# A change to a kernel

A Trainium2 kernel in Tile. Each change is traced through the code before it is run; then its result is given, and at the end why.

## The inputs

The reference program's inputs, by name, type and shape:

~~~text
x: float32 [4, 1024, 512]
ctx_1024: float32 [4, 1024, 512]
L0_xattn_Wq: float32 [512, 512]
L0_xattn_Wk: float32 [512, 512]
L0_xattn_Wv: float32 [512, 512]
L0_xattn_bv: float32 [512]
L0_xattn_Wo: float32 [512, 512]
L0_xattn_bo: float32 [512]
L0_ffn_controller: float32 [512, 32, 4]
L0_ffn_f1: float32 [512, 32, 4, 32]
L0_ffn_bias: float32 [32, 4, 32]
L0_ffn_f2: float32 [32, 4, 32, 512]
~~~

## The kernel

This version passes the check below.

~~~python
import math
from collections import deque
from contextlib import ExitStack
import concourse.bass as bass
import concourse.tile as tile
from concourse import mybir
from concourse.bass import ds, ts
from concourse.masks import make_identity
from concourse._compat import with_exitstack
F32 = mybir.dt.float32
BF16 = mybir.dt.bfloat16
AF = mybir.ActivationFunctionType
ALU = mybir.AluOpType
AX = mybir.AxisListType
PSUM = bass.MemoryType.PSUM
P = 128
EPS = 1e-5
NEG = -3.0e38
def layernorm_stats(nc, pool, x, n, eps_exp):
    stats = pool.tile([P, n, 6], F32, tag="ln_stats", name="ln_stats")
    mv = pool.tile([P, n, 2], F32, tag="ln_mv", name="ln_mv")
    rstd = pool.tile([P, n], F32, tag="ln_rstd", name="ln_rstd")
    for i in range(n):
        nc.vector.bn_stats(stats[:, i, :], x[:, i, :])
        nc.vector.bn_aggr(mv[:, i, :], stats[:, i, :])
    nc.vector.tensor_scalar_add(rstd, mv[:, :, 1], EPS)
    nc.gpsimd.tensor_tensor(rstd, rstd, eps_exp[:, :n], ALU.pow)
    return mv, rstd
@with_exitstack
def attention_phase(ctx: ExitStack, tc, consts, x, ctxT, wqT, wkT, wvT, bv, woT, bo, x2_dram):
    nc = tc.nc
    ident, ident16, mhalf = consts
    B, D, S = ctxT.shape
    HD = 32
    NC = D // P
    NT = S // P
    R = P // HD
    HS = 512
    scale = 1.0 / math.sqrt(HD)
    NU = B * NC
    wpool = ctx.enter_context(tc.tile_pool(name="attn_w", bufs=1))
    cpool = ctx.enter_context(tc.tile_pool(name="attn_ctx", bufs=3))
    kvpool = ctx.enter_context(tc.tile_pool(name="attn_kv", bufs=3))
    qpool = ctx.enter_context(tc.tile_pool(name="attn_q", bufs=2))
    ppool = ctx.enter_context(tc.tile_pool(name="attn_p", bufs=7))
    apool = ctx.enter_context(tc.tile_pool(name="attn_acc", bufs=3))
    spool = ctx.enter_context(tc.tile_pool(name="attn_small", bufs=2))
    opool = ctx.enter_context(tc.tile_pool(name="attn_out", bufs=2))
    ps_s = ctx.enter_context(tc.tile_pool(name="ps_s", bufs=3, space=PSUM))
    ps_av = ctx.enter_context(tc.tile_pool(name="ps_av", bufs=1, space=PSUM))
    ps_m = ctx.enter_context(tc.tile_pool(name="ps_m", bufs=1, space=PSUM))
    weights = {}
    def load_weight(key, src):
        w = wpool.tile([P, NC, D], F32, tag=f"w_{key}", name=f"w_{key}")
        nc.sync.dma_start(w, src.rearrange("(c p) n -> p c n", p=P))
        weights[key] = w
    cts, xnTs = {}, {}
    def load_ctx(b, half):
        ct = cpool.tile([P, NC, HS], F32, tag="ct", name=f"ct_{b}_{half}")
        nc.sync.dma_start(ct, ctxT[b, :, ts(half, HS)].rearrange("(c p) t -> p c t", p=P))
        cts[b, half] = ct
    x_t = x.rearrange("b (h t p) d -> b h p t d", p=P, t=4)
    def ln_steps(b):
        held = {}
        def begin(half):
            if half == 0:
                xnTs[b] = qpool.tile([P, NC, S], F32, tag="xnT", name=f"xnT_{b}", bufs=1)
            xt = qpool.tile([P, 4, D], F32, tag="xt", name=f"xt_{b}_{half}", bufs=1)
            nc.sync.dma_start(xt, x_t[b, half])
            held[half] = (xt, *layernorm_stats(nc, spool, xt, 4, mhalf))
        def step(t):
            half, i = divmod(t, 4)
            if i == 0:
                begin(half)
            xt, mv, rstd = held[half]
            xn = qpool.tile([P, D], F32, tag="xn", name=f"xn_{b}_{t}")
            nc.vector.tensor_scalar(
                xn, xt[:, i, :], mv[:, i, 0:1], rstd[:, i : i + 1], ALU.subtract, ALU.mult
            )
            px = ps_m.tile([P, NC, P], F32, tag="pm", name=f"px_{b}_{t}")
            for c in range(NC):
                nc.tensor.transpose(px[:, c, :], xn[:, ts(c, P)], ident)
            nc.scalar.copy(xnTs[b][:, :, ts(t, P)], px)
        return [lambda t=t: step(t) for t in range(NT)]
    ks, vs, qs = {}, {}, {}
    def kq_steps(u):
        b, hc = divmod(u, NC)
        def k_step(half):
            if half == 0:
                ks[u] = kvpool.tile([P, S], F32, tag="kT", name=f"kT_{u}")
            pk = ps_m.tile([P, HS], F32, tag="pm", name=f"pk_{u}_{half}")
            for c in range(NC):
                nc.tensor.matmul(
                    pk, lhsT=weights["k"][:, c, ts(hc, P)], rhs=cts[b, half][:, c, :],
                    start=(c == 0), stop=(c == NC - 1),
                )
                yield
            nc.scalar.copy(ks[u][:, ts(half, HS)], pk)
        def q_step(half):
            if half == 0:
                qs[u] = kvpool.tile([P, S], F32, tag="qT", name=f"qT_{u}")
            pq = ps_m.tile([P, HS], F32, tag="pm", name=f"pq_{u}_{half}")
            for c in range(NC):
                nc.tensor.matmul(
                    pq, lhsT=weights["q"][:, c, ts(hc, P)], rhs=xnTs[b][:, c, ts(half, HS)],
                    start=(c == 0), stop=(c == NC - 1),
                )
                yield
            nc.scalar.activation(qs[u][:, ts(half, HS)], pq, AF.Copy, scale=scale)
        return [q_step(0), k_step(0), q_step(1), k_step(1)]
    def v_steps(u):
        b, hc = divmod(u, NC)
        def v_step(half):
            if half == 0:
                vs[u] = kvpool.tile([P, NT, P], F32, tag="v", name=f"v_{u}", bufs=2)
            pv = ps_m.tile([P, 4, P], F32, tag="pm", name=f"pv_{u}_{half}")
            for t in range(4):
                for c in range(NC):
                    nc.tensor.matmul(
                        pv[:, t, :], lhsT=cts[b, half][:, c, ts(t, P)],
                        rhs=weights["v"][:, c, ts(hc, P)],
                        start=(c == 0), stop=(c == NC - 1),
                    )
                yield
            nc.vector.tensor_tensor(
                vs[u][:, ts(half, 4), :], pv,
                bv_sb[:, ts(hc, P)].unsqueeze(1).to_broadcast([P, 4, P]), ALU.add,
            )
        return [v_step(0), v_step(1)]
    atTs = {}
    def o_steps(b):
        def o_step(t):
            xt = opool.tile([P, D], F32, tag="xr", name=f"xr_{b}_{t}")
            nc.sync.dma_start(xt, x[b, ts(t, P), :])
            nc.gpsimd.tensor_tensor(xt, xt, bo_sb, ALU.add)
            po = ps_m.tile([P, D], F32, tag="pm", name=f"po_{b}_{t}")
            for c in range(NC):
                nc.tensor.matmul(
                    po, lhsT=atTs[b * NC + c][:, ts(t, P)], rhs=weights["o"][:, c, :],
                    start=(c == 0), stop=(c == NC - 1),
                )
                yield
            x2 = opool.tile([P, D], F32, tag="x2", name=f"x2_{b}_{t}")
            nc.vector.tensor_tensor(x2, po, xt, ALU.add)
            nc.gpsimd.dma_start(x2_dram[ds(b * S + t * P, P), :], x2)
        return [o_step(t) for t in range(NT)]
    masks = []
    for name, base in (("first", 0), ("strict", -1)):
        m = wpool.tile([P, P], BF16, tag=f"mask_{name}", name=f"mask_{name}")
        nc.gpsimd.memset(m, 0.0)
        nc.gpsimd.affine_select(
            out=m, in_=m, compare_op=ALU.is_ge, fill=NEG, base=base,
            pattern=[[-(P + 2), P]], channel_multiplier=P + 1,
        )
        masks.append(m)
    ones16 = wpool.tile([P, P], BF16, tag="ones16", name="ones16")
    nc.gpsimd.memset(ones16, 1.0)
    pick = wpool.tile([P, 4, HD], F32, tag="pick", name="pick")
    spread = wpool.tile([P, 4, P], F32, tag="spread", name="spread")
    nc.gpsimd.memset(pick, 0.0)
    for g in range(4):
        for m in range(g, HD, 4):
            nc.gpsimd.memset(pick[:, g, m : m + 1], 1.0)
        nc.vector.tensor_copy(
            spread[:, g, :].rearrange("p (r m) -> p r m", m=HD),
            ident.rearrange("p (r m) -> p r m", m=HD)[:, :, g : g + 1].to_broadcast([P, R, HD]),
        )
    mxs_tiles = []
    for n in range(2):
        m = wpool.tile([P, 4, R, HD], BF16, tag=f"mxs{n}", name=f"mxs{n}")
        nc.vector.memset(m, 0.0)
        mxs_tiles.append(m)
    nms, mxTs = {}, {}
    pieces = [(i, c0, min(HS, (i + 1) * P - c0)) for i in range(NT) for c0 in range(0, (i + 1) * P, HS)]
    def score_piece(u, k):
        i, c0, n = pieces[k]
        kT, qT = ks[u], qs[u]
        half = i // 4
        if (u, half) not in nms:
            nms[u, half] = spool.tile([P, 2, 4, R], F32, tag=f"nm{half}", name=f"nm_{u}_{half}")
        nm = nms[u, half]
        scs = [
            ps_s.tile([P, 2, HS], F32, tag="sc", name=f"sc_{u}_{k}_{g}") for g in range(2)
        ]
        diag = c0 + n == (i + 1) * P
        for r in range(R):
            rr = ds(r * HD, HD)
            nc.tensor.matmul(
                scs[r // 2][:, r % 2, :n], lhsT=qT[rr, ts(i, P)], rhs=kT[rr, ds(c0, n)],
                start=True, stop=not diag,
            )
        if diag:
            for r in range(R):
                nc.tensor.matmul(
                    scs[r // 2][:, r % 2, ds(n - P, P)], lhsT=ident16,
                    rhs=masks[0 if i == 0 else 1], start=False, stop=True,
                )
        for g in range(2):
            nc.vector.tensor_reduce(
                nm[:, c0 // HS, i % 4, ts(g, 2)], scs[g][:, :, :n], AX.X, ALU.max, negate=True
            )
    def split_maxima(u, half):
        nm = nms.pop((u, half))
        if half == 1:
            nc.vector.tensor_tensor(nm[:, 0], nm[:, 0], nm[:, 1], ALU.min)
        mxs = mxs_tiles[half]
        n = nm[:, 0]
        nc.vector.tensor_copy(mxs[:, :, :, 0], n)
        rest = spool.tile([P, 4, R], F32, tag="rest", name=f"rest_{u}_{half}")
        nc.vector.tensor_tensor(rest, n, mxs[:, :, :, 0], ALU.subtract)
        nc.vector.tensor_copy(mxs[:, :, :, 1], rest)
        nc.vector.tensor_tensor(rest, rest, mxs[:, :, :, 1], ALU.subtract)
        nc.vector.tensor_copy(mxs[:, :, :, 2], rest)
        pt = ps_m.tile([P, 4, P], BF16, tag="pm", name=f"pmx_{u}_{half}")
        for i in range(4):
            nc.tensor.transpose(pt[:, i, :], mxs[:, i].rearrange("p r m -> p (r m)"), ident16)
        mxT = spool.tile([P, HS], BF16, tag=f"mxT{half}", name=f"mxT_{u}_{half}")
        nc.vector.tensor_copy(mxT, pt.rearrange("p i q -> p (i q)"))
        mxTs[u, half] = mxT
    blocks = [(h, j) for h in range(2) for j in range(4 * (h + 1))]
    prs, accs, avs = {}, {}, {}
    def first_query(h, j):
        return max(0, j - 4 * h) * P
    def key_block(u, k):
        h, j = blocks[k]
        kT, qT, mxT = ks[u], qs[u], mxTs[u, h]
        q0 = first_query(h, j)
        n = HS - q0
        scs = [
            ps_s.tile([P, 2, HS], F32, tag="sc", name=f"st_{u}_{k}_{g}") for g in range(2)
        ]
        for r in range(R):
            rr = ds(r * HD, HD)
            nc.tensor.matmul(
                scs[r // 2][:, r % 2, :n], lhsT=kT[rr, ts(j, P)],
                rhs=qT[rr, ds(h * HS + q0, n)], start=True, stop=False,
            )
        for r in range(R):
            rr = ds(r * HD, HD)
            nc.tensor.matmul(
                scs[r // 2][:, r % 2, :n], lhsT=ones16[rr, :], rhs=mxT[rr, ds(q0, n)],
                start=False, stop=True,
            )
        prs[u, k] = []
        for g in range(2):
            pr = ppool.tile([P, 2, HS], F32, tag="pr", name=f"pr_{u}_{k}_{g}")
            nc.scalar.activation(pr[:, :, :n], scs[g][:, :, :n], AF.Exp)
            if j >= 4 * h:
                d = pr[:, :, :P]
                nc.gpsimd.affine_select(
                    out=d, in_=d, compare_op=ALU.is_ge, fill=0.0, base=0 if j == 0 else -1,
                    pattern=[[0, 2], [P + 1, P]], channel_multiplier=-(P + 2),
                )
            prs[u, k].append(pr)
        for g, engine in ((0, nc.vector), (1, nc.gpsimd)):
            pr = prs[u, k][g]
            if j == 1:
                acc = apool.tile([P, 2, HS], F32, tag="acc", name=f"acc_{u}_{h}_{g}")
                accs[u, h, g] = acc
                before = prs[u, k - 1][g]
                if q0:
                    engine.tensor_copy(acc[:, :, :q0], before[:, :, :q0])
                engine.tensor_tensor(acc[:, :, q0:], before[:, :, q0:], pr[:, :, :n], ALU.add)
            elif j > 1:
                acc = accs[u, h, g][:, :, q0:]
                engine.tensor_tensor(acc, acc, pr[:, :, :n], ALU.add)
    def weigh_values(u, k):
        h, j = blocks[k]
        q0 = first_query(h, j)
        last = 4 * (h + 1) - 1
        if j == 0:
            avs[u, h] = ps_av.tile([P, HS], F32, tag="av", name=f"av_{u}_{h}")
        pr = prs[u, k]
        for r in range(R):
            rr = ds(r * HD, HD)
            nc.tensor.matmul(
                avs[u, h][rr, q0:], lhsT=vs[u][:, j, rr], rhs=pr[r // 2][:, r % 2, : HS - q0],
                start=(j == 0), stop=(j == last),
            )
        if j == last:
            raw = opool.tile([P, HS], F32, tag="raw", name=f"raw_{u}_{h}")
            nc.scalar.copy(raw, avs.pop((u, h)))
            avs[u, h] = raw
        if k:
            prs.pop((u, k - 1), None)
    def normalize(u, h):
        pd = ps_m.tile([P, P], F32, tag="pm", name=f"pd_{u}_{h}")
        for g in range(4):
            for r in range(R):
                nc.tensor.matmul(
                    pd[ds(r * HD, HD), :], lhsT=pick[:, g, :],
                    rhs=accs[u, h, r // 2][:, r % 2, ts(g, P)],
                    start=(g == 0), stop=(g == 3),
                )
        rd = spool.tile([P, P], F32, tag="rd", name=f"rd_{u}_{h}")
        nc.vector.reciprocal(rd, pd)
        yield True
        pb = ps_m.tile([P, 4, P], F32, tag="pm", name=f"pb_{u}_{h}")
        for g in range(4):
            nc.tensor.matmul(pb[:, g, :], lhsT=spread[:, g, :], rhs=rd, start=True, stop=True)
        if h == 0:
            atTs[u] = opool.tile([P, S], F32, tag="atT", name=f"atT_{u}", bufs=5)
        nc.vector.tensor_tensor(
            atTs[u][:, ts(h, HS)], avs.pop((u, h)), pb.rearrange("p g q -> p (g q)"), ALU.mult
        )
    fill, due = deque(), deque()
    def run(steps):
        for step in steps:
            if callable(step):
                step()
            else:
                for _ in step:
                    pass
    def some(count):
        if due and next(due[0], None) is None:
            due.popleft()
        while count > 0 and fill:
            step = fill[0]
            if callable(step):
                fill.popleft()()
                count -= 1
            else:
                try:
                    next(step)
                    count -= 1
                except StopIteration:
                    fill.popleft()
    load_weight("q", wqT)
    ln0 = ln_steps(0)
    run(ln0[:1])
    load_ctx(0, 0)
    load_weight("k", wkT)
    load_ctx(0, 1)
    load_weight("v", wvT)
    bv_sb = wpool.tile([P, D], F32, tag="bv", name="bv_sb")
    nc.sync.dma_start(bv_sb, bv.partition_broadcast(P))
    bo_sb = wpool.tile([P, D], F32, tag="bo", name="bo_sb")
    nc.sync.dma_start(bo_sb, bo.partition_broadcast(P))
    load_weight("o", woT)
    run(ln0[1:])
    run(kq_steps(0))
    STEPS = len(blocks)
    LAG = 2
    pending = deque()
    for u in range(-1, NU):
        b, hc = divmod(u, NC)
        todo = []
        if u >= 0:
            if hc == 0 and b > 0:
                todo += o_steps(b - 1)
        if u + 1 < NU:
            todo += v_steps(u + 1)
        if u + 2 < NU:
            todo += kq_steps(u + 2)
        if hc == 1 and b + 1 < B and u >= 0:
            todo += ln_steps(b + 1)
            load_ctx(b + 1, 0)
        if hc == 2 and b + 1 < B and u >= 0:
            load_ctx(b + 1, 1)
        fill.extend(todo)
        weight = sum(1 if callable(t) else 4 for t in todo)
        given = 0
        for k in range(STEPS):
            if u + 1 < NU:
                score_piece(u + 1, k)
                if k == 4:
                    split_maxima(u + 1, 0)
            share = weight * (k + 1) // STEPS - given
            some(share)
            given += share
            if u >= 0:
                if k == 1 and (u, 1) not in mxTs:
                    split_maxima(u, 1)
                key_block(u, k)
            if len(pending) > LAG - 1:
                pending.popleft()()
            if u >= 0:
                def after(u=u, k=k):
                    weigh_values(u, k)
                    h, j = blocks[k]
                    if j == 4 * (h + 1) - 1:
                        due.append(normalize(u, h))
                pending.append(after)
        run(fill)
        fill.clear()
    while pending:
        pending.popleft()()
    while due:
        some(0)
    run(o_steps(B - 1))
@with_exitstack
def ffn_phase(ctx: ExitStack, tc, consts, x2_dram, ctrl, f1, biasT, f2, tie, out, y_dram):
    nc = tc.nc
    ident, _, mhalf = consts
    N, D = x2_dram.shape
    ES, F, T = 128, 32, 32
    G = N // T
    NT = N // P
    NC = D // P
    NQ = ES // 4
    GH = G // 2
    keep = ctx.enter_context(tc.tile_pool(name="ffn_keep", bufs=1))
    permT = keep.tile([ES, N], F32, tag="permT", name="permT")
    inner = keep.tile([P, NQ, G], F32, tag="inner", name="inner")
    bias_sb = keep.tile([P, NQ], F32, tag="bias", name="bias_sb")
    nc.sync.dma_start(bias_sb, biasT)
    with ExitStack() as first:
        rows = first.enter_context(tc.tile_pool(name="ffn_rows", bufs=1))
        xn = rows.tile([P, NT, D], F32, tag="xn2", name="xn2")
        perm = rows.tile([P, NT, ES], F32, tag="perm", name="perm")
        with ExitStack() as routing:
            rpool = routing.enter_context(tc.tile_pool(name="ffn_route", bufs=2))
            rw = routing.enter_context(tc.tile_pool(name="ffn_route_w", bufs=1))
            ps_x = routing.enter_context(tc.tile_pool(name="ps_x", bufs=3, space=PSUM))
            ps_l = routing.enter_context(tc.tile_pool(name="ps_l", bufs=2, space=PSUM))
            ctrl_sb = rw.tile([P, NC, ES], F32, tag="ctrl", name="ctrl_sb")
            nc.sync.dma_start(ctrl_sb, ctrl.rearrange("(c p) e -> p c e", p=P))
            tie_sb = rw.tile([P, T], F32, tag="tie", name="tie_sb")
            nc.sync.dma_start(tie_sb, tie)
            NB = 4
            for q in range(NT // NB):
                xt = rpool.tile([P, NB, D], F32, tag="xt", name=f"xt2_{q}")
                nc.sync.dma_start(
                    xt, x2_dram[ts(q, NB * P), :].rearrange("(t p) d -> p t d", p=P)
                )
                mv, rstd = layernorm_stats(nc, rpool, xt, NB, mhalf)
                xnT = rpool.tile([P, NC, NB * P], F32, tag="xnT", name=f"xnT2_{q}")
                for i in range(NB):
                    t = q * NB + i
                    nc.vector.tensor_scalar(
                        xn[:, t, :], xt[:, i, :], mv[:, i, 0:1], rstd[:, i : i + 1],
                        ALU.subtract, ALU.mult,
                    )
                    px = ps_x.tile([P, NC, P], F32, tag="px", name=f"px2_{t}")
                    for c in range(NC):
                        nc.tensor.transpose(px[:, c, :], xn[:, t, ts(c, P)], ident)
                    nc.scalar.copy(xnT[:, :, ts(i, P)], px)
                pl = ps_l.tile([ES, NB * P], F32, tag="pl", name=f"pl_{q}")
                for c in range(NC):
                    nc.tensor.matmul(
                        pl, lhsT=ctrl_sb[:, c, :], rhs=xnT[:, c, :],
                        start=(c == 0), stop=(c == NC - 1),
                    )
                ng = NB * P // T
                lg = rpool.tile([ES, ng, T], F32, tag="lg", name=f"lg_{q}")
                nc.vector.tensor_tensor(
                    lg, pl.rearrange("e (g t) -> e g t", t=T),
                    tie_sb.unsqueeze(1).to_broadcast([ES, ng, T]), ALU.add,
                )
                mx = rpool.tile([ES, ng], F32, tag="mx", name=f"mx_{q}")
                nc.vector.tensor_reduce(mx, lg, AX.X, ALU.max)
                nc.vector.tensor_tensor(
                    permT[:, ts(q, NB * P)].rearrange("e (g t) -> e g t", t=T), lg,
                    mx.unsqueeze(2).to_broadcast([ES, ng, T]), ALU.is_equal,
                )
                pp = ps_x.tile([P, NB, ES], F32, tag="px", name=f"pp_{q}")
                for i in range(NB):
                    nc.tensor.transpose(pp[:, i, :], permT[:, ts(q * NB + i, P)], ident)
                nc.scalar.copy(perm[:, ts(q, NB), :], pp)
        dpool = first.enter_context(tc.tile_pool(name="ffn_disp", bufs=2))
        f1pool = first.enter_context(tc.tile_pool(name="ffn_f1", bufs=4))
        ps_d = first.enter_context(tc.tile_pool(name="ps_d", bufs=4, space=PSUM))
        ps_i = first.enter_context(tc.tile_pool(name="ps_i", bufs=4, space=PSUM))
        TH = NT // 2
        QB = NQ // 4
        for half in range(2):
            pis = [
                ps_i.tile([P, QB, GH], F32, tag="pi", name=f"pi_{half}_{k}") for k in range(4)
            ]
            for c in range(NC):
                f1s = []
                for k in range(4):
                    f1k = f1pool.tile([P, QB * P], F32, tag="f1", name=f"f1_{half}_{c}_{k}")
                    nc.sync.dma_start(f1k, f1[ts(c, P), ts(k, QB * P)])
                    f1s.append(f1k)
                disp = dpool.tile([P, ES, GH], F32, tag="disp", name=f"disp_{half}_{c}")
                disp_v = disp.rearrange("p e (t r) -> p r t e", r=4)
                for tb in range(TH // 4):
                    pds = [
                        ps_d.tile([P, 4, ES], F32, tag="pd", name=f"pd_{half}_{c}_{tb}_{r}")
                        for r in range(4)
                    ]
                    for i in range(4):
                        t = half * TH + tb * 4 + i
                        for r in range(4):
                            nc.tensor.matmul(
                                pds[r][:, i, :],
                                lhsT=xn[ts(r, T), t, ts(c, P)],
                                rhs=perm[ts(r, T), t, :],
                                start=True, stop=True,
                            )
                    for r in range(4):
                        dst = disp_v[:, r, ts(tb, 4), :]
                        if r % 2 == 0:
                            nc.vector.tensor_copy(dst, pds[r])
                        else:
                            nc.scalar.copy(dst, pds[r])
                for k in range(4):
                    for q in range(QB):
                        for j in range(4):
                            es = (k * QB + q) * 4 + j
                            nc.tensor.matmul(
                                pis[k][ts(j, F), q, :],
                                lhsT=f1s[k][:, ds((q * 4 + j) * F, F)],
                                rhs=disp[:, es, :],
                                start=(c == 0 and q == 0), stop=(c == NC - 1),
                                skip_group_check=True,
                            )
            for k in range(4):
                for q in range(QB):
                    nq = k * QB + q
                    nc.scalar.activation(
                        inner[:, nq, ts(half, GH)], pis[k][:, q, :], AF.Relu,
                        bias=bias_sb[:, nq : nq + 1],
                    )
    with ExitStack() as second:
        f2pool = second.enter_context(tc.tile_pool(name="ffn_f2", bufs=2))
        ypool = second.enter_context(tc.tile_pool(name="ffn_y", bufs=3))
        gpool = second.enter_context(tc.tile_pool(name="ffn_g", bufs=4))
        xpool = second.enter_context(tc.tile_pool(name="ffn_x", bufs=3))
        ps_y = second.enter_context(tc.tile_pool(name="ps_y", bufs=6, space=PSUM))
        ps_o = second.enter_context(tc.tile_pool(name="ps_o", bufs=2, space=PSUM))
        for qb in range(NQ // 8):
            f2b = f2pool.tile([P, 8, D], F32, tag="f2", name=f"f2_{qb}")
            nc.sync.dma_start(f2b, f2[ts(qb, 8 * P), :].rearrange("(q p) d -> p q d", p=P))
            for qi in range(8):
                q = qb * 8 + qi
                y = ypool.tile([G, 4, D], F32, tag="y", name=f"y_{q}")
                for j in range(4):
                    py = ps_y.tile([G, D], F32, tag="py", name=f"py_{q}_{j}")
                    nc.tensor.matmul(
                        py, lhsT=inner[ts(j, F), q, :], rhs=f2b[ts(j, F), qi, :],
                        start=True, stop=True,
                    )
                    if j % 2 == 0:
                        nc.vector.tensor_copy(y[:, j, :], py)
                    else:
                        nc.scalar.copy(y[:, j, :], py)
                nc.gpsimd.dma_start(y_dram[:, ts(q, 4), :], y)
        for t in range(NT):
            yg = gpool.tile([ES, 4, D], F32, tag="yg", name=f"yg_{t}")
            nc.sync.dma_start(yg, y_dram[ts(t, 4), :, :].rearrange("g e d -> e g d"))
            xt = xpool.tile([P, D], F32, tag="xr", name=f"xr_{t}")
            nc.sync.dma_start(xt, x2_dram[ts(t, P), :])
            po = ps_o.tile([P, D], F32, tag="po", name=f"po2_{t}")
            for r in range(4):
                nc.tensor.matmul(
                    po[ts(r, T), :], lhsT=permT[:, ds(t * P + r * T, T)], rhs=yg[:, r, :],
                    start=True, stop=True,
                )
            ot = xpool.tile([P, D], F32, tag="ot", name=f"ot_{t}")
            nc.vector.tensor_tensor(ot, po, xt, ALU.add)
            nc.gpsimd.dma_start(out[ts(t, P), :], ot)
@with_exitstack
def xattn_ffn(ctx: ExitStack, tc, x, ctxT, wqT, wkT, wvT, bv, woT, bo, ctrl, f1, biasT, f2, tie, out):
    nc = tc.nc
    B, S, D = x.shape
    N = B * S
    cpool = ctx.enter_context(tc.tile_pool(name="consts", bufs=1))
    dram = ctx.enter_context(tc.tile_pool(name="scratch", bufs=1, space=bass.MemoryType.DRAM))
    ident = cpool.tile([P, P], F32, tag="ident", name="ident")
    make_identity(nc, ident)
    ident16 = cpool.tile([P, P], BF16, tag="ident16", name="ident16")
    nc.vector.tensor_copy(ident16, ident)
    mhalf = cpool.tile([P, 4], F32, tag="mhalf", name="mhalf")
    nc.gpsimd.memset(mhalf, -0.5)
    consts = (ident, ident16, mhalf)
    x2_dram = dram.tile([N, D], F32, tag="x2d", name="x2_dram")
    y_dram = dram.tile([N // 32, 128, D], F32, tag="yd", name="y_dram")
    attention_phase(tc, consts, x, ctxT, wqT, wkT, wvT, bv, woT, bo, x2_dram)
    ffn_phase(tc, consts, x2_dram, ctrl, f1, biasT, f2, tie, out, y_dram)
def kernel(**inputs):
    import numpy as np
    import concourse.bacc as bacc
    from concourse.bass_utils import run_bass_kernel_spmd
    a = {k.replace("L0_", ""): np.asarray(v) for k, v in inputs.items()}
    B, S, D = a["x"].shape
    tie = np.arange(32, dtype=np.float32) * (np.float32(1e-6) / np.float32(31))
    arrays = {
        "x": a["x"],
        "ctxT": a["ctx_1024"].transpose(0, 2, 1),
        "wqT": a["xattn_Wq"].T,
        "wkT": a["xattn_Wk"].T,
        "wvT": a["xattn_Wv"].T,
        "bv": a["xattn_bv"],
        "woT": a["xattn_Wo"].T,
        "bo": a["xattn_bo"],
        "ctrl": a["ffn_controller"].reshape(D, 128),
        "f1": a["ffn_f1"].reshape(D, 4096),
        "biasT": a["ffn_bias"].reshape(32, 128).T,
        "f2": a["ffn_f2"].reshape(4096, D),
        "tie": np.broadcast_to(tie, (128, 32)),
    }
    arrays = {f"in_{k}_dram": np.ascontiguousarray(v) for k, v in arrays.items()}
    nc = bacc.Bacc("TRN2", target_bir_lowering=False, num_devices=1)
    args = [
        nc.dram_tensor(k, v.shape, mybir.dt.from_np(v.dtype), kind="ExternalInput").ap()
        for k, v in arrays.items()
    ]
    out = nc.dram_tensor("out_dram", (B * S, D), F32, kind="ExternalOutput").ap()
    with tile.TileContext(nc) as tc:
        xattn_ffn(tc, *args, out)
    r = run_bass_kernel_spmd(nc, [arrays], core_ids=[0])
    return r.results[0]["out_dram"].reshape(B, S, D)
~~~

## The check

Each version is built for the chip and then run in the instruction-level simulator with its race detector on. The run must end, and the outputs must be finite and agree with the reference within bounds. A version can fail by a data race, a semaphore race, a deadlock, NaN or inf, wrong values, a read of memory that it has not written, or a refusal by the build. The simulator fills memory that was never written with NaN and refuses most reads of bytes that still belong to an earlier tile. Tile gives a tile its slot at its first write; tiles of one tag take their slots in the order in which the code first writes them, while other ready work may be reordered; a deadlock over slots is found when the kernel is built. The race detector takes semaphore waits and drains, with what follows from them, as order. Queue order serves between TensorE's matmuls and transposes, except in the row-tile case below; on another engine it does not order a compute instruction's write after an earlier compute instruction's read, whatever the distance. It also counts as data races, when nothing orders them, two engines on one PSUM bank and 32-partition quadrant, reads included; two matmuls from different row tiles of one tiling mode into one bank and quadrant; and two Pool instructions in which different Q7 cores both read or both write the same 16 partitions, the cores being counted from each operand's start partition. A wait on an engine's compute instruction covers its earlier compute instructions. Most reads of SBUF or PSUM bytes last written under another tensor's name are refused, padding included.

## Change 1, to the kernel above

~~~diff
--- before.py
+++ after.py
@@ -38,12 +38,17 @@
     HS = 512
     scale = 1.0 / math.sqrt(HD)
     NU = B * NC
+    LARGE, SMALL, TURN = 0.86, 0.11, 0.09
+    now, dve, act, bank = [0.0], [0.0], [0.0], [0.0]
+    def given(engine, cost):
+        engine[0] = max(engine[0], now[0] + 0.2) + cost
+        return engine[0]
     wpool = ctx.enter_context(tc.tile_pool(name="attn_w", bufs=1))
     cpool = ctx.enter_context(tc.tile_pool(name="attn_ctx", bufs=3))
     kvpool = ctx.enter_context(tc.tile_pool(name="attn_kv", bufs=3))
     qpool = ctx.enter_context(tc.tile_pool(name="attn_q", bufs=2))
     ppool = ctx.enter_context(tc.tile_pool(name="attn_p", bufs=7))
-    apool = ctx.enter_context(tc.tile_pool(name="attn_acc", bufs=3))
+    apool = ctx.enter_context(tc.tile_pool(name="attn_acc", bufs=4))
     spool = ctx.enter_context(tc.tile_pool(name="attn_small", bufs=2))
     opool = ctx.enter_context(tc.tile_pool(name="attn_out", bufs=2))
     ps_s = ctx.enter_context(tc.tile_pool(name="ps_s", bufs=3, space=PSUM))
@@ -59,29 +64,39 @@
         ct = cpool.tile([P, NC, HS], F32, tag="ct", name=f"ct_{b}_{half}")
         nc.sync.dma_start(ct, ctxT[b, :, ts(half, HS)].rearrange("(c p) t -> p c t", p=P))
         cts[b, half] = ct
+    def load_step(b, half):
+        load_ctx(b, half)
+        return
+        yield
     x_t = x.rearrange("b (h t p) d -> b h p t d", p=P, t=4)
     def ln_steps(b):
-        held = {}
-        def begin(half):
+        held, ready = {}, {}
+        def load(half):
             if half == 0:
                 xnTs[b] = qpool.tile([P, NC, S], F32, tag="xnT", name=f"xnT_{b}", bufs=1)
             xt = qpool.tile([P, 4, D], F32, tag="xt", name=f"xt_{b}_{half}", bufs=1)
             nc.sync.dma_start(xt, x_t[b, half])
-            held[half] = (xt, *layernorm_stats(nc, spool, xt, 4, mhalf))
-        def step(t):
+            held[half] = xt
+        def center(t):
             half, i = divmod(t, 4)
             if i == 0:
-                begin(half)
+                held[half] = (held[half], *layernorm_stats(nc, spool, held[half], 4, mhalf))
             xt, mv, rstd = held[half]
             xn = qpool.tile([P, D], F32, tag="xn", name=f"xn_{b}_{t}")
             nc.vector.tensor_scalar(
                 xn, xt[:, i, :], mv[:, i, 0:1], rstd[:, i : i + 1], ALU.subtract, ALU.mult
             )
+            ready[t] = xn
+        def step(t):
+            if t % 4 < 3:
+                center(t + 1)
+            xn = ready.pop(t)
             px = ps_m.tile([P, NC, P], F32, tag="pm", name=f"px_{b}_{t}")
             for c in range(NC):
                 nc.tensor.transpose(px[:, c, :], xn[:, ts(c, P)], ident)
+            yield 4 * SMALL, act, 0.6
             nc.scalar.copy(xnTs[b][:, :, ts(t, P)], px)
-        return [lambda t=t: step(t) for t in range(NT)]
+        return load, center, step
     ks, vs, qs = {}, {}, {}
     def kq_steps(u):
         b, hc = divmod(u, NC)
@@ -94,7 +109,7 @@
                     pk, lhsT=weights["k"][:, c, ts(hc, P)], rhs=cts[b, half][:, c, :],
                     start=(c == 0), stop=(c == NC - 1),
                 )
-                yield
+                yield (LARGE,) if c < NC - 1 else (LARGE, act, 0.6)
             nc.scalar.copy(ks[u][:, ts(half, HS)], pk)
         def q_step(half):
             if half == 0:
@@ -105,9 +120,9 @@
                     pq, lhsT=weights["q"][:, c, ts(hc, P)], rhs=xnTs[b][:, c, ts(half, HS)],
                     start=(c == 0), stop=(c == NC - 1),
                 )
-                yield
+                yield (LARGE,) if c < NC - 1 else (LARGE, act, 0.6)
             nc.scalar.activation(qs[u][:, ts(half, HS)], pq, AF.Copy, scale=scale)
-        return [q_step(0), k_step(0), q_step(1), k_step(1)]
+        return [q_step(0), q_step(1)], [k_step(0), k_step(1)]
     def v_steps(u):
         b, hc = divmod(u, NC)
         def v_step(half):
@@ -121,29 +136,34 @@
                         rhs=weights["v"][:, c, ts(hc, P)],
                         start=(c == 0), stop=(c == NC - 1),
                     )
-                yield
+                yield (LARGE,) if t < 3 else (LARGE, dve, 0.7)
             nc.vector.tensor_tensor(
                 vs[u][:, ts(half, 4), :], pv,
                 bv_sb[:, ts(hc, P)].unsqueeze(1).to_broadcast([P, 4, P]), ALU.add,
             )
         return [v_step(0), v_step(1)]
     atTs = {}
-    def o_steps(b):
-        def o_step(t):
-            xt = opool.tile([P, D], F32, tag="xr", name=f"xr_{b}_{t}")
-            nc.sync.dma_start(xt, x[b, ts(t, P), :])
-            nc.gpsimd.tensor_tensor(xt, xt, bo_sb, ALU.add)
-            po = ps_m.tile([P, D], F32, tag="pm", name=f"po_{b}_{t}")
-            for c in range(NC):
-                nc.tensor.matmul(
-                    po, lhsT=atTs[b * NC + c][:, ts(t, P)], rhs=weights["o"][:, c, :],
-                    start=(c == 0), stop=(c == NC - 1),
-                )
-                yield
-            x2 = opool.tile([P, D], F32, tag="x2", name=f"x2_{b}_{t}")
-            nc.vector.tensor_tensor(x2, po, xt, ALU.add)
-            nc.gpsimd.dma_start(x2_dram[ds(b * S + t * P, P), :], x2)
-        return [o_step(t) for t in range(NT)]
+    residuals = {}
+    def load_residual(b, t):
+        xt = opool.tile([P, D], F32, tag="xr", name=f"xr_{b}_{t}", bufs=3)
+        nc.sync.dma_start(xt, x[b, ts(t, P), :])
+        nc.gpsimd.tensor_tensor(xt, xt, bo_sb, ALU.add)
+        residuals[b, t] = xt
+    def o_step(b, t, pool=ps_m, tag="pm", ahead=None):
+        if (b, t) not in residuals:
+            load_residual(b, t)
+        if ahead:
+            load_residual(*ahead)
+        po = pool.tile([P, D], F32, tag=tag, name=f"po_{b}_{t}")
+        for c in range(NC):
+            nc.tensor.matmul(
+                po, lhsT=atTs[b * NC + c][:, ts(t, P)], rhs=weights["o"][:, c, :],
+                start=(c == 0), stop=(c == NC - 1),
+            )
+            yield (LARGE,) if c < NC - 1 else (LARGE, dve, 0.7)
+        xt = residuals.pop((b, t))
+        nc.vector.tensor_tensor(xt, po, xt, ALU.add)
+        nc.gpsimd.dma_start(x2_dram[ds(b * S + t * P, P), :], xt)
     masks = []
     for name, base in (("first", 0), ("strict", -1)):
         m = wpool.tile([P, P], BF16, tag=f"mask_{name}", name=f"mask_{name}")
@@ -195,6 +215,8 @@
                     scs[r // 2][:, r % 2, ds(n - P, P)], lhsT=ident16,
                     rhs=masks[0 if i == 0 else 1], start=False, stop=True,
                 )
+        now[0] += LARGE * n / HS + TURN + (0.3 if diag else 0.0)
+        given(dve, 2 * (0.15 + 2.1e-3 * n))
         for g in range(2):
             nc.vector.tensor_reduce(
                 nm[:, c0 // HS, i % 4, ts(g, 2)], scs[g][:, :, :n], AX.X, ALU.max, negate=True
@@ -211,9 +233,12 @@
         nc.vector.tensor_copy(mxs[:, :, :, 1], rest)
         nc.vector.tensor_tensor(rest, rest, mxs[:, :, :, 1], ALU.subtract)
         nc.vector.tensor_copy(mxs[:, :, :, 2], rest)
+        given(dve, 1.0)
+        yield None
         pt = ps_m.tile([P, 4, P], BF16, tag="pm", name=f"pmx_{u}_{half}")
         for i in range(4):
             nc.tensor.transpose(pt[:, i, :], mxs[:, i].rearrange("p r m -> p (r m)"), ident16)
+        yield 0.3, dve, 0.4
         mxT = spool.tile([P, HS], BF16, tag=f"mxT{half}", name=f"mxT_{u}_{half}")
         nc.vector.tensor_copy(mxT, pt.rearrange("p i q -> p (i q)"))
         mxTs[u, half] = mxT
@@ -241,6 +266,8 @@
                 scs[r // 2][:, r % 2, :n], lhsT=ones16[rr, :], rhs=mxT[rr, ds(q0, n)],
                 start=False, stop=True,
             )
+        now[0] += (LARGE * 1.25) * n / HS + TURN
+        given(act, 2 * (0.2 + 1.8e-3 * n))
         prs[u, k] = []
         for g in range(2):
             pr = ppool.tile([P, 2, HS], F32, tag="pr", name=f"pr_{u}_{k}_{g}")
@@ -252,18 +279,23 @@
                     pattern=[[0, 2], [P + 1, P]], channel_multiplier=-(P + 2),
                 )
             prs[u, k].append(pr)
-        for g, engine in ((0, nc.vector), (1, nc.gpsimd)):
-            pr = prs[u, k][g]
-            if j == 1:
-                acc = apool.tile([P, 2, HS], F32, tag="acc", name=f"acc_{u}_{h}_{g}")
-                accs[u, h, g] = acc
-                before = prs[u, k - 1][g]
-                if q0:
-                    engine.tensor_copy(acc[:, :, :q0], before[:, :, :q0])
-                engine.tensor_tensor(acc[:, :, q0:], before[:, :, q0:], pr[:, :, :n], ALU.add)
-            elif j > 1:
-                acc = accs[u, h, g][:, :, q0:]
-                engine.tensor_tensor(acc, acc, pr[:, :, :n], ALU.add)
+    def add_sums(u, k, g, engine):
+        h, j = blocks[k]
+        q0 = first_query(h, j)
+        n = HS - q0
+        pr = prs[u, k][g]
+        if j == 1:
+            acc = apool.tile([P, 2, HS], F32, tag="acc", name=f"acc_{u}_{h}_{g}")
+            accs[u, h, g] = acc
+            before = prs[u, k - 1][g]
+            if q0:
+                engine.tensor_copy(acc[:, :, :q0], before[:, :, :q0])
+            engine.tensor_tensor(acc[:, :, q0:], before[:, :, q0:], pr[:, :, :n], ALU.add)
+        elif j > 1:
+            acc = accs[u, h, g][:, :, q0:]
+            engine.tensor_tensor(acc, acc, pr[:, :, :n], ALU.add)
+        if engine is nc.vector and j:
+            given(dve, 0.1 + 2.2e-3 * n)
     def weigh_values(u, k):
         h, j = blocks[k]
         q0 = first_query(h, j)
@@ -277,7 +309,9 @@
                 avs[u, h][rr, q0:], lhsT=vs[u][:, j, rr], rhs=pr[r // 2][:, r % 2, : HS - q0],
                 start=(j == 0), stop=(j == last),
             )
+        now[0] += LARGE * (HS - q0) / HS + TURN
         if j == last:
+            given(act, 0.6)
             raw = opool.tile([P, HS], F32, tag="raw", name=f"raw_{u}_{h}")
             nc.scalar.copy(raw, avs.pop((u, h)))
             avs[u, h] = raw
@@ -292,44 +326,74 @@
                     rhs=accs[u, h, r // 2][:, r % 2, ts(g, P)],
                     start=(g == 0), stop=(g == 3),
                 )
+        yield 0.9, dve, 1.0
         rd = spool.tile([P, P], F32, tag="rd", name=f"rd_{u}_{h}")
         nc.vector.reciprocal(rd, pd)
-        yield True
+        yield None
         pb = ps_m.tile([P, 4, P], F32, tag="pm", name=f"pb_{u}_{h}")
         for g in range(4):
             nc.tensor.matmul(pb[:, g, :], lhsT=spread[:, g, :], rhs=rd, start=True, stop=True)
+        yield 4 * 2 * SMALL, dve, 0.7
         if h == 0:
-            atTs[u] = opool.tile([P, S], F32, tag="atT", name=f"atT_{u}", bufs=5)
+            atTs[u] = opool.tile([P, S], F32, tag="atT", name=f"atT_{u}", bufs=7)
         nc.vector.tensor_tensor(
             atTs[u][:, ts(h, HS)], avs.pop((u, h)), pb.rearrange("p g q -> p (g q)"), ALU.mult
         )
-    fill, due = deque(), deque()
-    def run(steps):
-        for step in steps:
-            if callable(step):
-                step()
-            else:
-                for _ in step:
-                    pass
-    def some(count):
-        if due and next(due[0], None) is None:
-            due.popleft()
-        while count > 0 and fill:
-            step = fill[0]
-            if callable(step):
-                fill.popleft()()
-                count -= 1
-            else:
-                try:
-                    next(step)
-                    count -= 1
-                except StopIteration:
-                    fill.popleft()
+    fill, soon = deque(), deque()
+    open_step, owed = [None], [0.0]
+    def run(step):
+        for part in step:
+            if part:
+                now[0] += part[0]
+    def advance(step):
+        part = next(step, None)
+        if part is None:
+            return False
+        now[0] += part[0]
+        owed[0] -= part[0]
+        if len(part) == 1:
+            return True
+        bank[0] = given(part[1], part[2])
+        more = next(step, "end")
+        if more is None:
+            soon.append((now[0] + 1.5, step))
+        return False
+    def choose(force):
+        for i in range(len(soon)):
+            if soon[i][0] <= now[0] or (force and not fill):
+                step = soon[i][1]
+                del soon[i]
+                return step
+        return fill.popleft() if fill else None
+    def slot(credit):
+        owed[0] += credit
+        while owed[0] > 0:
+            if open_step[0] is None:
+                if now[0] < bank[0]:
+                    return
+                open_step[0] = choose(False)
+                if open_step[0] is None:
+                    return
+            if not advance(open_step[0]):
+                open_step[0] = None
+    def one_part():
+        if open_step[0] is None:
+            open_step[0] = choose(True)
+        if not advance(open_step[0]):
+            open_step[0] = None
+    def begin(step, wait):
+        next(step)
+        soon.append((now[0] + wait, step))
     load_weight("q", wqT)
-    ln0 = ln_steps(0)
-    run(ln0[:1])
+    ln_load, ln_center, ln_step = ln_steps(0)
+    ln_load(0)
+    ln_center(0)
     load_ctx(0, 0)
     load_weight("k", wkT)
+    for t in range(4):
+        run(ln_step(t))
+    ln_load(1)
+    ln_center(4)
     load_ctx(0, 1)
     load_weight("v", wvT)
     bv_sb = wpool.tile([P, D], F32, tag="bv", name="bv_sb")
@@ -337,57 +401,84 @@
     bo_sb = wpool.tile([P, D], F32, tag="bo", name="bo_sb")
     nc.sync.dma_start(bo_sb, bo.partition_broadcast(P))
     load_weight("o", woT)
-    run(ln0[1:])
-    run(kq_steps(0))
+    for t in range(4, NT):
+        run(ln_step(t))
+    for steps in kq_steps(0):
+        for step in steps:
+            run(step)
+    def o_todo(b, t0, t1):
+        return [o_step(b, t, ahead=(b, t + 1) if t + 1 < NT else None) for t in range(t0, t1)]
     STEPS = len(blocks)
     LAG = 2
-    pending = deque()
+    pending, sums = deque(), deque()
+    next_ln = None
     for u in range(-1, NU):
         b, hc = divmod(u, NC)
-        todo = []
-        if u >= 0:
-            if hc == 0 and b > 0:
-                todo += o_steps(b - 1)
-        if u + 1 < NU:
-            todo += v_steps(u + 1)
-        if u + 2 < NU:
-            todo += kq_steps(u + 2)
-        if hc == 1 and b + 1 < B and u >= 0:
-            todo += ln_steps(b + 1)
+        q_todo, k_todo = kq_steps(u + 2) if u + 2 < NU else ([], [])
+        v_todo = v_steps(u + 1) if u + 1 < NU else []
+        more = 0 <= b < B - 1
+        rows = []
+        if b > 0:
+            if hc == 0:
+                load_residual(b - 1, 0)
+            ends = (4, 6, 8, 8) if more else (2, 3, 5, 8)
+            rows = o_todo(b - 1, ends[hc - 1] if hc else 0, ends[hc])
+        norm = []
+        if more and hc == 1:
+            next_ln = ln_steps(b + 1)
+            next_ln[0](0)
+            next_ln[1](0)
+            norm = [next_ln[2](t) for t in range(4)]
             load_ctx(b + 1, 0)
-        if hc == 2 and b + 1 < B and u >= 0:
-            load_ctx(b + 1, 1)
-        fill.extend(todo)
-        weight = sum(1 if callable(t) else 4 for t in todo)
-        given = 0
+        elif more and hc == 2:
+            next_ln[0](1)
+            next_ln[1](4)
+            norm = [next_ln[2](t) for t in range(4, NT)]
+        if more and hc == 2:
+            fill.extend(v_todo + [load_step(b + 1, 1)] + norm + q_todo + k_todo + rows)
+        else:
+            fill.extend(q_todo + v_todo + k_todo + norm + rows)
+        total = 4 * LARGE * (len(fill) - len(norm)) + 4 * SMALL * len(norm) + 4.0
+        owed[0] = 0.0
         for k in range(STEPS):
             if u + 1 < NU:
                 score_piece(u + 1, k)
                 if k == 4:
-                    split_maxima(u + 1, 0)
-            share = weight * (k + 1) // STEPS - given
-            some(share)
-            given += share
+                    begin(split_maxima(u + 1, 0), 3.0)
+                if k == STEPS - 1:
+                    begin(split_maxima(u + 1, 1), 3.0)
+            slot(total / (2 * STEPS))
             if u >= 0:
-                if k == 1 and (u, 1) not in mxTs:
-                    split_maxima(u, 1)
+                h, j = blocks[k]
+                while (u, h) not in mxTs:
+                    one_part()
                 key_block(u, k)
-            if len(pending) > LAG - 1:
+            if sums:
+                sums.popleft()()
+            if len(pending) == LAG or (pending and u < 0):
                 pending.popleft()()
             if u >= 0:
-                def after(u=u, k=k):
+                def add(u=u, k=k):
+                    add_sums(u, k, 0, nc.vector)
+                def weigh(u=u, k=k):
                     weigh_values(u, k)
                     h, j = blocks[k]
                     if j == 4 * (h + 1) - 1:
-                        due.append(normalize(u, h))
-                pending.append(after)
-        run(fill)
-        fill.clear()
+                        soon.append((now[0], normalize(u, h)))
+                add_sums(u, k, 1, nc.gpsimd)
+                sums.append(add)
+                pending.append(weigh)
+            slot(total / (2 * STEPS))
+        while fill or open_step[0]:
+            one_part()
+    while sums:
+        sums.popleft()()
     while pending:
         pending.popleft()()
-    while due:
-        some(0)
-    run(o_steps(B - 1))
+    while soon or open_step[0]:
+        one_part()
+    for t in range(NT):
+        run(o_step(B - 1, t, ps_s, "sc", (B - 1, t + 1) if t + 1 < NT else None))
 @with_exitstack
 def ffn_phase(ctx: ExitStack, tc, consts, x2_dram, ctrl, f1, biasT, f2, tie, out, y_dram):
     nc = tc.nc
@@ -567,7 +658,8 @@
     consts = (ident, ident16, mhalf)
     x2_dram = dram.tile([N, D], F32, tag="x2d", name="x2_dram")
     y_dram = dram.tile([N // 32, 128, D], F32, tag="yd", name="y_dram")
-    attention_phase(tc, consts, x, ctxT, wqT, wkT, wvT, bv, woT, bo, x2_dram)
+    with tc.manual_schedule(engines={mybir.EngineType.PE}):
+        attention_phase(tc, consts, x, ctxT, wqT, wkT, wvT, bv, woT, bo, x2_dram)
     ffn_phase(tc, consts, x2_dram, ctrl, f1, biasT, f2, tie, out, y_dram)
 def kernel(**inputs):
     import numpy as np
~~~

### Trace

**Step 1. Hunks in order.**
- Cost numbers and `given`: Python floats only.
- `attn_acc` goes from 3 to 4 slots.
- `load_step` wraps `load_ctx` as a generator.
- `ln_steps` is split into load, center and step; it touches tags xt, xn, xnT and pm.
- `kq_steps`, `v_steps`: yields carry costs; q and k lists are separate.
- `o_step`: residual tile loaded ahead, tag xr at 3 slots, tag x2 removed, sum written in place.
- `split_maxima` becomes a generator and `normalize`, already one, gets new yields, around the one pm bank.
- `add_sums` leaves `key_block`; the DVE half is delayed.
- atT goes from 5 to 7 slots.
- A new driver: `fill`, `soon`, `open_step`, `owed`.
- The last o rows use `ps_s` tag sc.
- `tc.manual_schedule(engines={PE})` wraps the attention phase.

**Step 2. Shapes.** `ends = (4, 6, 8, 8)` is indexed by `hc` below NC, and only entry 3 of `(2, 3, 5, 8)` completes the last set of rows. So NC = 4, D = 512. `blocks` with two halves of HS = 512 gives S = 1024, NT = 8. One `po` of [P, 512] F32 fills one 2 KiB bank, which agrees.

**Step 3. The generator protocol.** Does `advance` ever lose a step? For `load_step`, `next` gives None after the DMA is emitted, and False closes the step. For `k_step`, three one-element yields return True, the fourth has three elements, then `next(step, "end")` emits the copy and returns "end". For `normalize`, the first part is `0.9, dve, 1.0`, the next call emits the reciprocal and yields None, so the step goes to `soon`; its second visit allocates `pb` and ends. `begin(split_maxima)` stops at `yield None` before `pt`. So a pm tile is always evacuated in the same step that opened it, before another pm tile opens.

**Step 4. pr slots.** Does delaying the DVE sum and the weighing overrun 7 slots? At `key_block(u, k)` the queue `pending` holds k−2 and k−1, four tiles; the new pair makes six. `sums` holds only k−1, whose `before` is k−2 when j = 1. Six is below 7, and `weigh_values(k-2)` is emitted before `key_block(k+1)`. This closes for first, middle and last k.

**Step 5. kT, qT and acc.** At iteration u, kT of u, u+1 and u+2 are live: three of three slots. kT of u−1 was last read by `key_block(u-1, 11)`, emitted before. For acc, halves (u,0) and (u,1) take four slots; the pair of (u+1,0) needs (u,0) read by its `pd` matmuls. `normalize(u,0)` joins `soon` when weigh j = 3 is emitted, at k = 5, and `choose` takes it before `fill`, well before iteration u+1.

**Step 6. In-place o_step.** `nc.vector.tensor_tensor(xt, po, xt, ALU.add)` has one PSUM input and an SBUF output with the same addresses; that operand mix meets the rule of at most one PSUM input. The outgoing DMA reads `xt`, and the third slot lets the next residual load ahead. For the tail, tag sc has [P, 2, HS] slots; `po` of [P, D] F32 fits in one.

**Step 7. Fixed PE order against v slots.** With `more and hc == 2`, `v_todo` comes first. v has two slots, so the DVE write of v(u+1) needs `weigh_values(u-1, 11)`, which is emitted in iteration u at k = 1. The credit per slot is about 36.7/24 = 1.53. Before that pop three slots have run, 4.6 in all, and a v step costs 3.44. Could a second pm tile be written on PE before the weighing? `if now[0] < bank[0]: return` and any step waiting in `soon` come in between, and the order depends on the float sums. A slot deadlock is conceivable here and is not settled by these numbers.

**Step 8. Is there room in SBUF?** Four tags change, so the total is formed in bytes per partition.
- consts: 512 + 256 + 16 = 784.
- attn_w: four weights of 4·512·4 = 8192 give 32768; masks 512, ones16 256, bv and bo 4096, pick 512, spread 2048, mxs 2048. Sum 42240.
- attn_ctx: 3 · 8192 = 24576.
- attn_kv: kT 12288, qT 12288, v 8192. Sum 32768.
- attn_q: xnT 16384, xt 8192, xn 4096. Sum 28672.
- attn_p: 7 · 4096 = 28672.
- attn_acc: 4 · 4096 = 16384.
- attn_small: (96 + 32 + 16 + 128 + 128 + 64 + 1024 + 1024 + 512) · 2 = 6048.
- attn_out: xr 3 · 2048 = 6144, raw 4096, atT 7 · 4096 = 28672. Sum 38912.

The running total is 784, 43024, 67600, 100368, 129040, 157712, 174096, 180144, 219056.

**Step 9. The limit.** The Trainium skill's page on SBUF gives 224 KiB active per partition and about 208 KiB usable once the 16 KiB DMA-descriptor scratch is reserved: 212992 bytes. The kernel issues GpSimd DMAs, which use that scratch. The total of 219056 exceeds 212992 by 6064 bytes, before any padding.

Does the count disagree with the passing code? Before the change acc was 12288 and attn_out was xr 4096, x2 4096, raw 4096, atT 20480 = 32768. That is 10240 less: 208816, which fits with 4176 bytes left. The same method therefore accepts the old version and refuses the new one. The removed x2 tag gives back 4096, but acc takes 4096, xr 2048 and atT 8192.

**Step 10. Could pools overlap?** All attention pools enter the same `ctx` of `attention_phase` and stay open to its end, and `cpool` stays open outside. No pool closes between, so the sum stands.

**Step 11. Weighing.** The space overrun holds on every schedule and is met while the kernel is built, before any simulated instruction. The possible slot cycle of step 7 ranks second, since it depends on the cost floats and would be found only if allocation succeeded. The main doubt is whether the allocator truly stops at 208 KiB; at 224 KiB the kernel would fit. The forecast is a refusal for lack of SBUF space.

Verdict before the run: the build refuses it (chance of passing: 30 in 100).

### Result

The version was refused by the build.

~~~text
ValueError: Not enough space for pool "attn_out" with 38 kb per partition, max_allocated=0 in MemoryType.SB. There was 31.875 kb per partition left
  Pool allocated at kernel.py:53
  line 694, in kernel: xattn_ffn(tc, *args, out)
~~~

## Trying a fix

Step 9 found this overrun: `attn_out` asks 38 kb, 31.875 are left. A third `ct` slot costs 8 kb; loading both halves after `v_todo` frees it. Likewise, `(2, 3, 5, 8)` keeps eight `atT` tiles live against 7; `(2, 5, 8, 8)` ends the rows before the eighth.

~~~diff
--- before.py
+++ after.py
@@ -45,5 +45,5 @@
         return engine[0]
     wpool = ctx.enter_context(tc.tile_pool(name="attn_w", bufs=1))
-    cpool = ctx.enter_context(tc.tile_pool(name="attn_ctx", bufs=3))
+    cpool = ctx.enter_context(tc.tile_pool(name="attn_ctx", bufs=2))
     kvpool = ctx.enter_context(tc.tile_pool(name="attn_kv", bufs=3))
     qpool = ctx.enter_context(tc.tile_pool(name="attn_q", bufs=2))
@@ -65,6 +65,7 @@
         nc.sync.dma_start(ct, ctxT[b, :, ts(half, HS)].rearrange("(c p) t -> p c t", p=P))
         cts[b, half] = ct
-    def load_step(b, half):
-        load_ctx(b, half)
+    def load_step(b):
+        load_ctx(b, 0)
+        load_ctx(b, 1)
         return
         yield
@@ -422,5 +423,5 @@
             if hc == 0:
                 load_residual(b - 1, 0)
-            ends = (4, 6, 8, 8) if more else (2, 3, 5, 8)
+            ends = (4, 6, 8, 8) if more else (2, 5, 8, 8)
             rows = o_todo(b - 1, ends[hc - 1] if hc else 0, ends[hc])
         norm = []
@@ -430,5 +431,4 @@
             next_ln[1](0)
             norm = [next_ln[2](t) for t in range(4)]
-            load_ctx(b + 1, 0)
         elif more and hc == 2:
             next_ln[0](1)
@@ -436,5 +436,5 @@
             norm = [next_ln[2](t) for t in range(4, NT)]
         if more and hc == 2:
-            fill.extend(v_todo + [load_step(b + 1, 1)] + norm + q_todo + k_todo + rows)
+            fill.extend(v_todo + [load_step(b + 1)] + norm + q_todo + k_todo + rows)
         else:
             fill.extend(q_todo + v_todo + k_todo + norm + rows)
~~~

With 39.875 kb left, `attn_out` fits with 1.875 kb over. Both old `ct` tiles have had their last readers in `v_todo` before the new loads. With the old `ends`, `pb` could hold the pm bank while its product waited for an `atT` slot that a later row frees. The remaining risk is another slot cycle on the fixed TensorE order, such as v at the start of an iteration; the bank guard should hold there. Chance of passing: 77 in 100.

The patched version passed the check.

The run confirms that two `ct` slots make room and that the new order builds and passes; it was not run on a chip. The patch cures the space fault for the check. It gives up the load of half 0 at `hc == 1`. The `ends` hunk was not tested alone. Instead, `attn_p` at 6, `raw` at 1 and `xr` at 2 would fit by the byte count; that set was not run.

## Why change 1 failed

Pools that are open together must fit the partition; that rule comes from the message, and the limit of about 208 KiB from the Trainium skill's page on SBUF. Before the change `attn_acc` was 4096 bytes smaller, which left 36736 bytes for an `attn_out` of 32768. The difference between the count and the room in the message is only partly padding; how it divides is not printed.

On a chip. The build refuses this version, so no program exists and nothing reaches a chip.

The trace in hindsight. The forecast was right. Steps 8 and 9 decided it, and every pool sum recounts.

Step 7 is false for `b` = 0 in "about 36.7/24": there no `rows` are queued, so `total` is 29.84 and the credit 1.24, or 3.73 over three slots instead of 4.6. The larger figure needs `b` > 0. Both sums exceed the 3.44 of a v step, so the step's open question stood.

The 6064 of step 9 was given before padding; the message's gap is 6272 bytes.

The result settles step 11's doubt: the allocator stops near 208 KiB, not 224. The patched version keeps `v_todo` first at `hc == 2` with the same total there, and it built and ran without the cycle of step 7. Step 5 counts the slots of kT and acc but not those of `atT`, which also depend on when the last rows are queued. Whether the old `ends` would have met a slot cycle was not run.

To carry over. When a change raises `bufs`, adds a tag or enlarges a tile in pools that stay open together near the SBUF limit, add up the bytes of every tag's largest tile times its slots and compare with about 208 KiB per partition, crediting removed tags.
